# A change to a kernel

A Trainium2 kernel in Tile. Each change is traced through the code before it is run; then its result is given, and at the end why.

## The inputs

From the reference program:

~~~python
kernel_name = 'mk_flamingo_gated_d1_seqx_r8_f94d82'
~~~

The reference program's inputs, by name, type and shape:

~~~text
x: float32 [64, 128, 128]
ctx_1024: float32 [64, 77, 128]
g_xattn: float32 [1]
g_ffn: float32 [1]
L0_xattn_Wk: float32 [128, 128]
L0_xattn_Wq: float32 [128, 128]
L0_xattn_Wv: float32 [128, 128]
L0_ffn_sim_matrix: float32 [128, 16]
L0_ffn_gates: float32 [16]
L0_ffn_q_proj: float32 [16, 128, 128]
L0_ffn_k_proj: float32 [16, 128, 128]
L0_ffn_v_proj: float32 [16, 128, 128]
L0_ffn_o_proj: float32 [16, 128, 128]
~~~

## The kernel

This version passes the check below. Parts that the changes do not touch are left out, as marked.

~~~python
import math
import numpy as np
from contextlib import ExitStack
import concourse.bass as bass
import concourse.tile as tile
from concourse import mybir
from concourse.masks import make_identity
from concourse._compat import with_exitstack
F32 = mybir.dt.float32
BF16 = mybir.dt.bfloat16
I32 = mybir.dt.int32
AF = mybir.ActivationFunctionType
ALU = mybir.AluOpType
AX = mybir.AxisListType
LN_EPS = 1e-5
NORM_EPS = 1e-12
@with_exitstack
def gated_xattn_moe_kernel(
    ctx: ExitStack,
    tc: tile.TileContext,
    x: bass.AP,
    cx: bass.AP,
# ... lines 23 to 34 left out
):
    nc = tc.nc
    B, T, C = x.shape
    S = cx.shape[1]
    E = sim.shape[1]
    P = 128
    assert T == P and C == P and S <= P
    G = 4
    NG = B // G
    NT = G * T
    RB = 8
    assert RB * E == P
    PAIRS = [
        tuple(int(e, 16) for e in pair)
# ... lines 49 to 56 left out
    NPAIR = len(PAIRS)
    NTILE = B * T // P
    NFIX = 2 * NTILE
    NMORE = 104
    HALF = NTILE // 2
    SPARE = HALF - 1
    def grown(k):
        if k == 0:
            return 0, 0
        spread = 6 + 0.3 * k
        return max(0, math.ceil(1.44 * k - spread)), math.floor(1.44 * k + spread)
    def tiles_at(j):
        at = [t for t in range(HALF) if grown(t)[0] <= j < grown(t + 1)[1]]
        for k in range(HALF, 0, -1):
            if NMORE - grown(k)[1] <= j < NMORE - grown(k - 1)[0]:
                at.append(NTILE - k)
        if grown(HALF)[0] <= j < NMORE - grown(HALF)[0]:
            at.append(SPARE)
        return min(at), max(at)
    assert sorted(PAIRS) == [(a, b) for a in range(E) for b in range(a + 1, E)]
    NI = 256
    LIFT = 1024.0
    assert LIFT > G * T
    NOFF = 5
    NB = 16
    assert NFIX + NMORE <= NI and NFIX == P
    ROW = C + E
    SROW = ROW + 8
    SCALE = 1.0 / math.sqrt(C)
    LATER = mybir.DependencyInfo(mybir.DependencyClass.NoSync, mybir.DependencyReason.DATA)
    FP16 = mybir.dt.float16
    SYNC = mybir.DependencyInfo(mybir.DependencyClass.Sync, mybir.DependencyReason.DATA)
    IN_RANGE = "made on the chip from counts that add up to the number of tokens"
    const = ctx.enter_context(tc.tile_pool(name="const", bufs=1))
    dram = ctx.enter_context(tc.tile_pool(name="dram", bufs=1, space=bass.MemoryType.DRAM))
    xrow = dram.tile([B * T, ROW], F32, tag="xrow", name="xrow")
    qkvrow = dram.tile([B * T, 3 * C], F32, tag="qkvrow", name="qkvrow")
    orow = dram.tile([B * T, C], F32, tag="orow", name="orow")
    ident = const.tile([P, P], F32, tag="ident", name="ident")
    make_identity(nc, ident)
    WST = 4 * C
    w_all = const.tile([P, E, WST], F32, tag="w_all", name="w_all")
    w_flat = w_all.rearrange("p e c -> p (e c)")
    SLOT = {"q": 0, "k": 1, "v": 2, "o": 3}
    def proj(n, e):
        return w_all[:, e, SLOT[n] * C : (SLOT[n] + 1) * C]
    tg_x = const.tile([P, 1], F32, tag="tg_x", name="tg_x")
    tg_f = const.tile([P, 1], F32, tag="tg_f", name="tg_f")
    std = const.tile([P, B], F32, tag="std", name="std")
    flag = const.tile([1, 1], I32, tag="flag", name="flag")
    def softmax(small, psc, ex, n, scale=None, many=G, scaled=False):
        nm = small.tile([P, G], F32, tag="nm", name=f"nm_{n}")[:, :many]
        nc.vector.tensor_reduce(nm, psc, AX.X, ALU.max, negate=True)
# ... lines 110 to 113 left out
        sums = small.tile([P, G], F32, tag="sums", name=f"sums_{n}")[:, :many]
# ... lines 115 to 124 left out
    def transposed(bank, pool, src, rows, cols, tag, n, copy=None, many=G, later=None):
        pt = bank(f"pt_{tag}_{n}")
        for j in range(many):
            made = nc.tensor.transpose(
                pt[:cols, j * rows : (j + 1) * rows],
                src[:, j, :],
                ident[:rows, :rows],
            )
            if later is not None and j == 0:
                tc.add_manual_dep(made.ins, later.ins.name, LATER, reason="between stages")
        dst = pool.tile([cols, G * rows], F32, tag=tag, name=f"{tag}_{n}")
        (copy or nc.scalar.copy)(dst[:, : many * rows], pt[:cols, : many * rows])
        return dst
    def between(bank, n, old, kind):
        unused = bank("unused")
        for k in range(n):
            new = nc.tensor.matmul(unused[:, :P], ident, ident, start=True, stop=True)
            if k == 0:
                tc.add_manual_dep(new.ins, old.ins.name, kind, reason="between stages")
            else:
                tc.add_manual_dep(new.ins, done.ins.name, LATER, reason="between stages")
            done = new
        return done
    def by_batch(rows, b0, n, lo, hi):
        return rows[b0 * T : (b0 + n) * T, lo:hi].rearrange("(b t) c -> t b c", t=T)
    def in_steps(streams, at_once=1):
        running, step = [], 0
        while streams or running:
            for _ in range(at_once if step == 0 else 1):
                if streams:
                    running.append(streams.pop(0))
            for s in list(running):
                if next(s, "done") == "done":
                    running.remove(s)
            step += 1
    @with_exitstack
    def first_stage(ctx, keep, begun):
        con = ctx.enter_context(tc.tile_pool(name="con_a", bufs=1))
        io = ctx.enter_context(tc.tile_pool(name="io", bufs=8))
        rows = ctx.enter_context(tc.tile_pool(name="rows", bufs=5))
        work = ctx.enter_context(tc.tile_pool(name="work", bufs=3))
        small = ctx.enter_context(tc.tile_pool(name="small", bufs=6))
        route_p = ctx.enter_context(tc.tile_pool(name="route", bufs=2))
        ps = ctx.enter_context(tc.tile_pool(name="ps_a", bufs=8, space=bass.MemoryType.PSUM))
        def c(tag, shape, dtype=F32):
            return con.tile(shape, dtype, tag=tag, name=tag)
        def bank(name, dtype=F32):
            return ps.tile([P, 512 if dtype == F32 else 1024], dtype, tag="tmp", name=name)
        def iota(name, shape, pattern, base, mult, dtype=F32):
            raw = c(f"{name}_i", shape, I32)
            nc.gpsimd.iota(raw, pattern=pattern, base=base, channel_multiplier=mult)
            done = c(name, shape, dtype)
            nc.gpsimd.tensor_copy(done, raw)
            return done
        def load(g):
            xt = io.tile([P, G, ROW], F32, tag="xt", name=f"xt_{g}")
            nc.sync.dma_start(xt[:, :, 0:C], x[g * G : (g + 1) * G].rearrange("b t c -> t b c"))
            ct = io.tile([S, G, C], F32, tag="ct", bufs=4, name=f"ct_{g}")
            nc.sync.dma_start(ct, cx[g * G : (g + 1) * G].rearrange("b s c -> s b c"))
            return xt, ct
# ... lines 185 to 193 left out
        loaded = {g: load(g) for g in range(3)}
        mhalf = c("mhalf", [P, 2 * RB])
# ... lines 196 to 232 left out
        def routing_constants():
            rank = iota("rank", [P, E], [[-1, E]], E, 0)
            identb = c("identb", [P, P], BF16)
            nc.gpsimd.tensor_copy(identb, ident)
            onesb = c("onesb", [P, P], BF16)
            nc.gpsimd.memset(onesb, 1.0)
            below = keep.tile([P, P], F32, tag="below", name="below")
            nc.gpsimd.affine_select(
                below,
                ones,
                pattern=[[1, P]],
                compare_op=ALU.is_gt,
                fill=0.0,
                base=0,
                channel_multiplier=-1,
            )
            belowb = keep.tile([P, P], BF16, tag="belowb", name="belowb")
            nc.gpsimd.tensor_copy(belowb, below)
            made["below"] = below
            made["lifted"] = c("lifted", [P, P], BF16)
            nc.vector.scalar_tensor_tensor(
                made["lifted"], ident, LIFT, below, ALU.mult, ALU.add
            )
            return rank, identb, onesb, belowb
        def pair_constants():
            table = np.zeros((NPAIR, E), np.float32)
            for n, (a, b) in enumerate(PAIRS):
                table[n, [a, b]] = 1.0
            wide = np.zeros((RB, E, RB, NPAIR), np.float32)
            for j in range(RB):
                wide[j, :, j, :] = table.T
            tables = (table, wide.reshape(P, RB * NPAIR))
            member = keep.tile([NPAIR, E], BF16, tag="member", name="member")
            members = c("members", [P, RB, NPAIR], BF16)
            for to, rows in zip((member, members.rearrange("p b n -> p (b n)")), tables):
                held = nc.inline_tensor(rows.astype(mybir.dt.np(BF16)), name=f"pairs_{len(rows)}")
                nc.scalar.dma_start(to, held.ap())
            tiles = np.arange(NTILE)
            before_t = (tiles[:, None] < tiles).astype(np.float32)
            before_t[:, HALF:] = np.where(tiles[:, None] >= tiles[HALF:], -1.0, 0.0)
            sums_t = np.ones((NTILE, NTILE + 1), np.float32)
            sums_t[:, :HALF] = tiles[:, None] <= tiles[:HALF]
            sums_t[:, HALF:NTILE] = tiles[:, None] >= tiles[HALF:]
            table = np.zeros((P, 4), np.float32)
            for t in range(NTILE):
                table[[t, NTILE + t], 0] = t + 1
                table[[t, NTILE + t], 1] = NFIX - 2 - 3 * t + (0 if t < HALF else NFIX + NMORE)
                k = t + 1 if t < HALF else NTILE - t
                lo, hi = grown(k)
                table[t, 2:] = -2 * k - (lo + hi) / 2, ((hi - lo) / 2 + 0.25) ** 2
            table[NTILE, 2:] = -NFIX - NMORE / 2, (NMORE / 2 + 0.25) ** 2
            spread = keep.tile([NTILE, 3 * NTILE + 1], BF16, tag="spread", name="spread")
            limits = const.tile([P, 4], F32, tag="limits", name="limits")
            wide = np.concatenate([before_t, before_t, sums_t], 1)
            for to, rows in ((spread, wide.astype(mybir.dt.np(BF16))), (limits, table)):
                nc.scalar.dma_start(to, nc.inline_tensor(rows, name=f"tiles_{rows.shape[1]}").ap())
            tok, b = np.arange(P)[:, None], np.arange(B)[None, :]
            t0 = np.repeat(T * np.arange(NTILE)[None, :], P, 0) - (P / 2 - 0.5)
            rest = (SPARE * C, SPARE * 3 * C, SPARE * SROW, 0, SPARE * SROW + ROW)
            last = np.zeros((P, 1))
            last[:NOFF, 0] = rest
            rounds = np.repeat(T * NB * np.arange(B // NB)[None, :] - 1, P, 0)
            wide = np.concatenate([tok + T * (b % NB) + 1, t0, t0 + T, rounds, last], 1)
            facts = const.tile([P, wide.shape[1]], F32, tag="facts", name="facts")
            whole = np.repeat(np.concatenate([np.arange(P) - (P / 2 - 0.5), T * np.arange(NTILE)])[None, :], P, 0)
            whole_h = keep.tile([P, P + NTILE], FP16, tag="whole", name="whole")
            half, t_no = np.arange(P)[:, None] // NTILE, np.arange(P)[:, None] % NTILE - SPARE
            two = np.arange(E // 2)[None, :]
            parts = np.zeros((P, 3, E // 2, NOFF))
            parts[:, 0, :, 0] = C * t_no
            parts[:, 0, :, 1] = 3 * C * t_no
            for o in (2, 4):
                parts[:, 0, :, o] = 128 * t_no
                parts[:, 1, :, o] = (SROW - 128) * t_no
            parts[:, 0, :, 3] = WST * (2 * two + half)
            parts[:, 2, :, 4] = 2 * two + half - E
            more = np.concatenate(
                [np.repeat(np.arange(1, NI + 1)[None, :], P, 0), parts.reshape(P, -1)], 1
            )
            items_b = const.tile([P, more.shape[1]], BF16, tag="items_b", name="items_b")
            for to, rows in ((facts, wide), (whole_h, whole), (items_b, more)):
                rows = rows.astype(mybir.dt.np(to.dtype))
                nc.scalar.dma_start(to, nc.inline_tensor(rows, name=f"facts_{rows.shape[1]}").ap())
            return member, members, spread, limits, facts, whole_h, items_b
        within = keep.tile([P, B], F32, tag="within", name="within")
        pairT = keep.tile([NPAIR, B * T], BF16, tag="pairT", name="pairT")
        in_group = keep.tile([NPAIR, NG], F32, tag="in_group", name="in_group")
        before = keep.tile([NPAIR, NG + 1], F32, tag="before", name="before")
        nc.gpsimd.memset(before[:, 0:1], 0.0)
        active = keep.tile([P, B], F32, tag="active", name="active")
        def statistics(st, src):
            for j in range(G):
                nc.vector.bn_stats(st[:, j, :], src[:, j, 0:C])
        def variance(st, n, nb, more=0.0):
            d, cv = (
                small.tile([P, RB], F32, tag=t, name=f"{t}_{n}")[:, 0:nb] for t in ("apart", "cv")
            )
            st = st[:, 0:nb, :]
            nc.vector.tensor_tensor(d, st[:, :, 1], st[:, :, 4], ALU.subtract)
            nc.vector.tensor_tensor(cv, st[:, :, 2], st[:, :, 5], ALU.add)
            nc.vector.scalar_tensor_tensor(d, d, C / 4.0, d, ALU.mult, ALU.mult)
            nc.vector.scalar_tensor_tensor(cv, cv, more, d, ALU.add, ALU.add)
            return cv
        def centre_weights(e):
            pc = bank(f"pc_{e}")
            at = w_all[:, e, 0 : 3 * C]
            nc.tensor.matmul(pc[:, : 3 * C], centre, at, start=True, stop=True)
            nc.scalar.copy(at, pc[:, : 3 * C])
        made = {"pairs": pair_constants()}
        WEIGHTS_AT = {3: ("q", q_proj), 5: ("k", k_proj), 7: ("v", v_proj), 9: ("o", o_proj)}
        unit_of = [(g // 2, g % 2, 2) for g in range(NG - 2)]
        unit_of += [(NG // 2 - 1, 0, 1), (NG // 2, 0, 1)]
        def group(g):
            u, h, n = unit_of[g]
            b_u, nb = (g - h) * G, n * G
            xt, ct = loaded.pop(g)
            if g + 3 < NG:
                loaded[g + 3] = load(g + 3)
            if g in WEIGHTS_AT:
                which, src = WEIGHTS_AT[g]
                nc.sync.dma_start(
                    w_all[:, :, SLOT[which] * C : (SLOT[which] + 1) * C], src.rearrange("e c h -> c e h")
                )
            xT = transposed(bank, work, xt[:, :, 0:C], P, C, "xT", g)
            ctT = transposed(bank, work, ct, S, C, "ctT", g)
            if h == 0:
                st = small.tile([P, RB, nc.vector.BN_STATS_DIM], F32, tag="st", name=f"st_x_{u}")
                statistics(st[:, 0:G, :], xt)
            if g == 0:
                made["route"] = routing_constants()
            yield
            if h == 0:
                if n > 1:
                    statistics(st[:, G:nb, :], loaded[g + 1][0])
                rs_u = variance(st, f"x_{u}", nb, C * LN_EPS)
                nc.gpsimd.tensor_tensor(rs_u, rs_u, mhalf[:, 0:nb], ALU.pow)
                made[u] = (
                    rows.tile([P, RB, ROW], F32, tag="xr", name=f"xr_{u}"),
                    small.tile([P, RB, nc.vector.BN_STATS_DIM], F32, tag="st2", name=f"st2_{u}"),
                    rs_u,
                )
            xr, st2, rs_u = made[u]
            mine = slice(h * G, (h + 1) * G)
            rs = rs_u[:, mine]
            pk = bank(f"pk_{g}")
            nc.tensor.matmul(pk[:, : G * S], qk, ctT, start=True, stop=True)
            keysT = keys[g % 3]
            nc.scalar.copy(keysT[:, :, :S], pk[:, : G * S].rearrange("p (b s) -> p b s", b=G))
            vals = work.tile([S, G, ROW], F32, tag="vals", bufs=5, name=f"vals_{g}")
            for k in range(0, G, 2):
                pv = bank(f"pv_{g}_{k}")[:S, : 2 * ROW].rearrange("s (b c) -> s b c", b=2)
                for j in range(2):
                    nc.tensor.matmul(
# ... lines 386 to 403 left out
            ex = work.tile([P, G, S], F32, tag="ex", name=f"ex_{g}")
# ... lines 405 to 408 left out
            gsum = small.tile([P, G], F32, tag="gsum", name=f"gsum_{g}")
# ... lines 410 to 431 left out
            yield
            statistics(st2[:, mine, :], x1)
            if g >= NG - E // 4:
                for e in range(4):
                    centre_weights((g - NG + E // 4) * 4 + e)
            if h + 1 < n:
                return
            del made[u]
            xr = xr[:, 0:nb, :]
            cv = variance(st2, f"f_{u}", nb)
            rstd, rn, var, big = (
                small.tile([P, RB], F32, tag=t, name=f"{t}_{u}")[:, 0:nb]
                for t in ("rstd", "rn", "var", "big")
            )
            nc.vector.tensor_scalar(var, cv, 1.0 / C, LN_EPS, ALU.mult, ALU.add)
            nc.vector.scalar_tensor_tensor(big, var, NORM_EPS * NORM_EPS, cv, ALU.mult, ALU.max)
            nc.gpsimd.tensor_tensor(rn, big, mhalf[:, 0:nb], ALU.pow)
            yield
            yield
            rank, identb, onesb, belowb = made["route"]
            full = [P, nb, E]
            def t3(tag, dtype=F32):
                return route_p.tile([P, RB, E], dtype, tag=tag, name=f"{tag}_{u}")[:, 0:nb, :]
            def t2(tag):
                return route_p.tile([P, RB], F32, tag=tag, name=f"{tag}_{u}")[:, 0:nb]
            def over_experts(a):
                return a[:, :, None].to_broadcast(full)
            def over_batches(a):
                return a[:, None, :].to_broadcast(full)
            lg = t3("lg")
            read = nc.vector.tensor_tensor(lg, xr[:, :, C:ROW], over_experts(rn), ALU.mult)
            tc.add_manual_dep(read.ins, made["att"].ins.name, LATER, reason="power takes long")
            power = nc.gpsimd.tensor_tensor(rstd, var, mhalf[:, 0:nb], ALU.pow)
            tc.add_manual_dep(power.ins, read.ins.name, SYNC, reason="wanted later")
            nc.gpsimd.tensor_tensor(std[:, b_u : b_u + nb], var, rstd, ALU.mult)
            nc.vector.tensor_tensor(lg, lg, over_batches(gate_sb), ALU.subtract)
            w = t3("w")
            nc.scalar.activation(w, lg, AF.Exp)
            picked = []
            left = lg
            top = None
            for i in range(2):
                m = t2(f"m{i}")
                nc.vector.tensor_reduce(m, left, AX.X, ALU.max)
                if i == 0:
                    top = m
                at = t3(f"at{i}")
                nc.vector.tensor_tensor(at, left, over_experts(m), ALU.is_equal)
                nc.vector.tensor_tensor(at, at, over_batches(rank), ALU.mult)
                first = t2(f"first{i}")
                nc.vector.tensor_reduce(first, at, AX.X, ALU.max)
                one = t3(f"one{i}")
                nc.vector.tensor_tensor(one, over_batches(rank), over_experts(first), ALU.is_equal)
                picked.append(one)
                if i == 0:
                    left = t3("left")
                    nc.vector.scalar_tensor_tensor(left, one, -1e30, lg, ALU.mult, ALU.add)
            two = t3("two", BF16)
            nc.vector.tensor_add(two, picked[0], picked[1])
            yield
            members = made["pairs"][1]
            pt = bank(f"pt_two_{u}", BF16)
            nc.tensor.transpose(pt[: nb * E, :P], two.rearrange("p b e -> p (b e)"), identb)
            twoT = work.tile([P, P], BF16, tag="twoT", name=f"twoT_{u}")[: nb * E, :]
            nc.scalar.copy(twoT, pt[: nb * E, :P])
            none = t2("none")
            nc.vector.tensor_scalar(none, top, 0.0, None, ALU.is_le)
            mask = t3("mask")
            nc.vector.tensor_tensor(mask, two, over_experts(none), ALU.mult)
            nc.vector.scalar_tensor_tensor(mask, lg, 0.0, mask, ALU.is_gt, ALU.max)
            nc.vector.tensor_reduce(active[:, b_u : b_u + nb], mask, AX.X, ALU.add)
            nc.vector.scalar_tensor_tensor(w, w, 1.0, mask, ALU.max, ALU.mult)
            tot = t2("tot")
            nc.vector.tensor_reduce(tot, w, AX.X, ALU.add)
            nc.vector.reciprocal(tot, tot)
            nc.vector.tensor_mul(tot, tot, rstd)
            nc.vector.tensor_tensor(xr[:, :, C:ROW], w, over_experts(tot), ALU.mult)
            nc.sync.dma_start(by_batch(xrow, b_u, nb, 0, ROW), xr)
            yield
            at = work.tile([P, RB, NPAIR], BF16, tag="at", bufs=2, name=f"at_{u}")
            for k in range(n):
                gg = g - h + k
                po = bank(f"po_{gg}")[:, : G * NPAIR]
                nc.tensor.matmul(
                    po, twoT, members[: nb * E, k * G : (k + 1) * G, :], start=True, stop=True
                )
                nc.scalar.activation(
                    at[:, k * G : (k + 1) * G, :].rearrange("p b n -> p (b n)"),
                    po,
                    AF.Relu,
                    bias=minus1,
                )
                pp = bank(f"pp_{gg}")
                for j in range(G):
                    nc.tensor.matmul(
                        pp[:NPAIR, j * P : (j + 1) * P],
                        members[: nb * E, k * G + j, :],
                        twoT,
                        start=True,
                        stop=True,
                    )
                nc.scalar.activation(
                    pairT[:, gg * NT : (gg + 1) * NT],
                    pp[:NPAIR, :],
                    AF.Relu,
                    bias=minus1[:NPAIR],
                    accum_out=in_group[:, gg : gg + 1],
                )
                nc.gpsimd.tensor_tensor(
                    before[:, gg + 1 : gg + 2],
                    before[:, gg : gg + 1],
                    in_group[:, gg : gg + 1],
                    ALU.add,
                )
            yield
            for k in range(n):
                b0 = b_u + k * G
                mine = at[:, k * G : (k + 1) * G, :]
                pr = bank(f"pr_{b0}")[:, : G * NPAIR].rearrange("p (b n) -> p b n", b=G)
                nc.tensor.matmul(pr, made["lifted"], mine, start=True, stop=False)
                for j in range(G - 1):
                    left = G - 1 - j
                    nc.tensor.matmul(
                        pr[:, j + 1 :, :],
                        onesb,
                        mine[:, j : j + 1, :].to_broadcast([P, left, NPAIR]),
                        start=False,
                        stop=(left == 1),
                    )
                nc.vector.tensor_reduce(within[:, b0 : b0 + G], pr, AX.X, ALU.max)
        in_steps([group(g) for g in range(NG)])
        most = small.tile([P, 1], F32, tag="most", name="most")
        nc.vector.tensor_reduce(most, active, AX.X, ALU.max)
        pm = bank("pm")
        nc.tensor.transpose(pm[:1, :P], most, ident)
        most1 = keep.tile([1, 1], F32, tag="most1", name="most1")
        nc.vector.tensor_reduce(most1, pm[:1, :P], AX.X, ALU.max)
        begun.update(
            most1=most1,
            within=within, pairT=pairT, before=before, belowb=belowb_of(made), pairs=made["pairs"], below=made["below"], keep=keep
        )
    def belowb_of(made):
        return made["route"][3]
    @with_exitstack
    def order(ctx, begun, place_i, source, ahead):
        within, pairT, before, belowb, below, keep = (
            begun[n] for n in ("within", "pairT", "before", "belowb", "below", "keep")
        )
        member, _, spread, limits, facts, whole, items_b = begun["pairs"]
# ... lines 581 to 583 left out
        sp = ctx.enter_context(tc.tile_pool(name="order", bufs=1))
        ps = ctx.enter_context(tc.tile_pool(name="ps_o", bufs=1, space=bass.MemoryType.PSUM))
        def t(tag, shape, dtype=F32):
            return keep.tile(shape, dtype, tag=tag, name=tag)
        def bank(tag):
            return ps.tile([P, 512], F32, tag=tag, name=tag)
        MID, COARSE = P / 2 - 0.5, 1.5 * 2.0**30
        num = before[:, NG : NG + 1]
        po = bank("po")
# ... lines 593 to 631 left out
        met = const.tile([P, E], F32, tag="met", name="met")
# ... lines 633 to 638 left out
        pr = bank("pr")
# ... lines 640 to 658 left out
        at_lo = sp.tile([P, B, P], FP16, tag="at_lo", name="at_lo")
        at_hi = sp.tile([P, B, NTILE], FP16, tag="at_hi", name="at_hi")
        at_id = sp.tile([P, B, NTILE], FP16, tag="at_id", name="at_id")
        K = 8
        for b0 in range(0, B, K):
# ... lines 664 to 686 left out
        R = [P, B // NB, NTILE]
# ... lines 688 to 697 left out
    def list_items(sp, bank, ahead, met, limits, facts, items_b, items):
        def t(tag, shape, dtype=F32):
            return sp.tile(shape, dtype, tag=tag, name=tag)
        rest_off = facts[:NOFF, 3 * B + B // NB :]
        H = E // 2
# ... lines 703 to 710 left out
        for half in range(2):
# ... lines 712 to 722 left out
        for k in range(H):
            is_nth = sp.tile([P, NI], BF16, tag="is_nth", bufs=3, name=f"is_nth_{k}")
# ... lines 725 to 736 left out
    LOADS = 8
    class Offsets:
        def __init__(self, engine, items, row, first, step=0, start=0, beyond=0):
            self.engine, self.items, self.row, self.first = engine, items, row, first
            self.step, self.start, self.end = step, start, start + beyond
            self.most = (E - 1) * WST if row == 3 else (NTILE - 1) * step + self.end
        def of(self, i):
            if i % LOADS == 0:
                at = self.first + i
                _, self.values = nc.values_load_multi_w_load_instructions(
                    self.items[self.row : self.row + 1, at : at + LOADS],
                    engines=(self.engine.engine,),
                    min_val=0,
                    max_val=self.most,
                    skip_runtime_bounds_check_because=IN_RANGE,
                )
            return self.values[i % LOADS]
        def tile_of(self, i):
            lo, hi = tiles_at(i) if self.first == NFIX else (i, i)
            return nc.s_assert_within(
                self.of(i),
                lo * self.step + self.start,
                hi * self.step + self.end,
                skip_runtime_bounds_check_because=IN_RANGE,
            )
    def in_turn(ready, fixed, more, store, writes, ahead):
# ... lines 763 to 771 left out
        def do(lo, hi, is_shared, item):
            nonlocal known, last, shared, run
            while known < min(hi + ahead, NTILE):
                ready(known)
                known += 1
            item()
            last, shared, run = (lo, hi), is_shared, 0 if is_shared else run + 1
# ... lines 779 to 812 left out
        assert stored == NTILE
    def apart(made, new):
        for old in made:
            tc.declare_no_dep(new.ins, old.ins, reason="other rows")
        made.append(new)
    def behind(read, written):
        for s in written:
            tc.add_manual_dep(read.ins, s.ins.name, SYNC, reason="rows from all over")
    @with_exitstack
    def project(ctx, source, items, given, xg, acc):
        xt_pool = ctx.enter_context(tc.tile_pool(name="xt_b", bufs=1))
        slots = ctx.enter_context(tc.tile_pool(name="slots", bufs=8))
        ps = ctx.enter_context(tc.tile_pool(name="ps_b", bufs=8, space=bass.MemoryType.PSUM))
        xT = xt_pool.tile([P, NTILE * P], F32, tag="xT", name="xT")
        nc.vector.memset(xg.rearrange("p (t c) -> p t c", c=SROW)[:, :, ROW:], 0.0)
        def fetch(t):
            nc.gpsimd.indirect_dma_start(
                xg[:, t * SROW : t * SROW + ROW],
                None,
                xrow,
                bass.IndirectOffsetOnAxis(ap=source[:, t : t + 1], axis=0),
            )
        def ready(t):
            pt = ps.tile([P, 512], F32, tag="tmp", name=f"ptx_{t}")
            nc.tensor.transpose(pt[:, :P], xg[:, t * SROW : t * SROW + C], ident)
            nc.scalar.copy(xT[:, t * P : (t + 1) * P], pt[:, :P])
        made = []
        def store(t):
            apart(
                made,
                nc.gpsimd.indirect_dma_start(
                    qkvrow,
                    bass.IndirectOffsetOnAxis(ap=source[:, t : t + 1], axis=0),
                    acc[:, t * 3 * C : (t + 1) * 3 * C],
                    None,
                ),
            )
            if t + LEAD < NTILE:
                fetch(t + LEAD)
# ... lines 852 to 855 left out
        LEAD = 36
        for t in range(LEAD):
            fetch(t)
        def bank(name):
            return ps.tile([P, 512], F32, tag="tmp", name=name)
        list_items(xt_pool, bank, *given, items)
        def weighted(name, slot, w, s, there, add):
            py = ps.tile([P, 512], F32, tag="tmp", name=name)
            products.append(nc.tensor.matmul(
                py[:, : 3 * C], slot, w_flat[:, bass.ds(w, 3 * C)], start=True, stop=True
            ))
            scale = xg[:, bass.ds(s, 1)]
            if add:
                nc.vector.scalar_tensor_tensor(
                    there, py[:, : 3 * C], scale, there, ALU.mult, ALU.add
                )
            else:
                nc.vector.tensor_scalar(there, py[:, : 3 * C], scale, None, ALU.mult)
        def fixed(t, k):
            weighted(
                f"py_{t}_{k}",
                xT[:, t * P : (t + 1) * P],
                at_w[k].of(t),
                at_s[k].tile_of(t),
                acc[:, t * 3 * C : (t + 1) * 3 * C],
                k > 0,
            )
        def more(i):
            slot = slots.tile([P, P], F32, tag="slot", name=f"slot_{i}")
            nc.scalar.copy(slot, xT[:, bass.ds(at_x.tile_of(i), P)])
            there = acc[:, bass.ds(at_acc.tile_of(i), 3 * C)]
            weighted(f"pm_{i}", slot, at_w[2].of(i), at_s[2].tile_of(i), there, True)
# ... lines 888 to 891 left out
    def attend(ctx, place_i, stored, last_product, acc):
        io = ctx.enter_context(tc.tile_pool(name="io_c", bufs=5))
        work = ctx.enter_context(tc.tile_pool(name="work_c", bufs=3))
        small = ctx.enter_context(tc.tile_pool(name="small_c", bufs=4))
        ps = ctx.enter_context(tc.tile_pool(name="ps_c", bufs=8, space=bass.MemoryType.PSUM))
        def bank(name):
            return ps.tile([P, 512], F32, tag="tmp", name=name)
# ... lines 899 to 901 left out
        def load(g):
            b0, n = starts[g], sizes[g]
            qkv = acc[:, b0 * 3 * C : (b0 + n) * 3 * C].rearrange("p (b c) -> p b c", b=n)
            queue = nc.scalar if g == 1 else nc.sync
            behind(queue.dma_start(qkv, by_batch(qkvrow, b0, n, 0, 3 * C)), stored)
            return qkv
        loaded = {g: load(g) for g in range(5)}
        made = []
        idle = between(bank, 42, last_product, LATER)
        def group(g):
            b0, n = starts[g], sizes[g]
            qkv = loaded.pop(g)
            if g + 5 < len(sizes):
                loaded[g + 5] = load(g + 5)
            scale = lambda to, at: nc.scalar.mul(to, at, SCALE)
            qT = transposed(
                bank, work, qkv[:, :, 0:C], P, C, "qT", g, copy=scale, many=n,
                later=idle if g == 0 else None,
            )
            kT = transposed(
                bank, work, qkv[:, :, C : 2 * C], P, C, "kT", g, copy=nc.vector.tensor_copy, many=n
            )
            yield
            psc = bank(f"psc2_{g}").rearrange("p (b s) -> p b s", s=P)[:, :n, :]
            for j in range(n):
                nc.tensor.matmul(
                    psc[:, j, :],
                    qT[:, j * P : (j + 1) * P],
                    kT[:, j * P : (j + 1) * P],
                    start=True,
                    stop=True,
                )
            ex = work.tile([P, G, T], F32, tag="ex2", name=f"ex2_{g}")[:, :n, :]
            sums = softmax(small, psc, ex, f"f_{g}", many=n, scaled=True)
            yield
            gsum = small.tile([P, G], F32, tag="gsum2", name=f"gsum2_{g}")[:, :n]
            nc.vector.reciprocal(gsum, sums)
            nc.vector.scalar_tensor_tensor(
                gsum, gsum, tg_f, std[:, b0 : b0 + n], ALU.mult, ALU.mult
            )
            exT = transposed(bank, work, ex, P, P, "ex2T", g, many=n)
            yield
            po = bank(f"po_{g}").rearrange("p (b c) -> p b c", c=C)[:, :n, :]
            for j in range(n):
                nc.tensor.matmul(
                    po[:, j, :],
                    exT[:, j * P : (j + 1) * P],
                    qkv[:, j, 2 * C : 3 * C],
                    start=True,
                    stop=True,
                )
            o = io.tile([P, G, C], F32, tag="o", name=f"o_{g}")
            nc.vector.tensor_tensor(
                o[:, :n, :], po, gsum[:, :, None].to_broadcast([P, n, C]), ALU.mult
            )
            for j in range(n):
                b = b0 + j
                apart(
                    made,
                    nc.gpsimd.indirect_dma_start(
                        orow,
                        bass.IndirectOffsetOnAxis(ap=place_i[:, b : b + 1], axis=0),
                        o[:, j, :],
                        None,
                    ),
                )
# ... lines 968 to 970 left out
    def output(ctx, source, items, xg, scattered, acc):
        io = ctx.enter_context(tc.tile_pool(name="io_d", bufs=6))
        slots = ctx.enter_context(tc.tile_pool(name="slots_d", bufs=8))
        ps = ctx.enter_context(tc.tile_pool(name="ps_d", bufs=8, space=bass.MemoryType.PSUM))
# ... lines 975 to 978 left out
        def bank(name):
            return ps.tile([P, 512], F32, tag="tmp", name=name)
        idle = between(bank, 18, scattered[-4], SYNC)
        def fetch(t):
            n = sizes[t]
            og = io.tile([P, G, C], F32, tag="og", name=f"og_{t}")[:, :n, :]
            queue = nc.scalar if t == 1 else nc.sync
            behind(queue.dma_start(og, by_batch(orow, t, n, 0, C)), scattered)
            pt = bank(f"pto_{t}")
            for j in range(n):
                new = nc.tensor.transpose(pt[:, j * P : (j + 1) * P], og[:, j, :], ident)
                if t == 0:
                    tc.add_manual_dep(new.ins, idle.ins.name, LATER, reason="between stages")
            nc.scalar.copy(oT[:, t * P : (t + n) * P], pt[:, : n * P])
        made = []
        def store(t):
            apart(
                made,
                nc.gpsimd.indirect_dma_start(
                    rows_out,
                    bass.IndirectOffsetOnAxis(ap=source[:, t : t + 1], axis=0),
                    xg[:, t * SROW : t * SROW + C],
                    None,
                ),
            )
# ... lines 1004 to 1007 left out
        def ready(t):
            if t in sizes:
                fetch(t)
        def weighted(name, slot, w, s, there):
            py = ps.tile([P, 512], F32, tag="tmp", name=name)
            nc.tensor.matmul(
                py[:, :C], slot, w_flat[:, 3 * C :][:, bass.ds(w, C)], start=True, stop=True
            )
            scale = xg[:, bass.ds(s, 1)]
            nc.vector.scalar_tensor_tensor(there, py[:, :C], scale, there, ALU.mult, ALU.add)
        def fixed(t, k):
            there = xg[:, t * SROW : t * SROW + C]
            weighted(
                f"pz_{t}_{k}", oT[:, t * P : (t + 1) * P], at_w[k].of(t), at_s[k].tile_of(t), there
            )
        def more(i):
            slot = slots.tile([P, P], F32, tag="slot", name=f"slot_{i}")
            nc.scalar.copy(slot, oT[:, bass.ds(at_x.tile_of(i), P)])
            there = xg[:, bass.ds(at_acc.tile_of(i), C)]
            weighted(f"pn_{i}", slot, at_w[2].of(i), at_s[2].tile_of(i), there)
        in_turn(ready, fixed, more, store, False, 3)
    @with_exitstack
    def dense(ctx):
        io = ctx.enter_context(tc.tile_pool(name="io_f", bufs=2))
        work = ctx.enter_context(tc.tile_pool(name="work_f", bufs=1))
        small = ctx.enter_context(tc.tile_pool(name="small_f", bufs=2))
        scaled = ctx.enter_context(tc.tile_pool(name="scaled", bufs=4))
        wide = ctx.enter_context(tc.tile_pool(name="wide", bufs=1))
        rows = ctx.enter_context(
            tc.tile_pool(name="rows_f", bufs=2, space=bass.MemoryType.DRAM)
        )
        ps_acc = ctx.enter_context(
            tc.tile_pool(name="ps_acc", bufs=4, space=bass.MemoryType.PSUM)
        )
        ps = ctx.enter_context(tc.tile_pool(name="ps_f", bufs=4, space=bass.MemoryType.PSUM))
        def bank(name):
            return ps.tile([P, 512], F32, tag="tmp", name=name)
        for g in range(NG):
            xw = io.tile([P, G, ROW], F32, tag="xw", name=f"xw_{g}")
# ... lines 1047 to 1050 left out
            row = rows.tile([E, NT], F32, tag="row", name=f"row_{g}")
            nc.sync.dma_start(row, wT)
            wb = wide.tile([P, E, NT], F32, tag="wb", name=f"wb_{g}")
# ... lines 1054 to 1057 left out
            acc = {n: ps_acc.tile([P, NT], F32, tag="acc", name=f"acc_{n}_{g}") for n in "qkv"}
            for e in range(E):
                xs = scaled.tile([P, NT], F32, tag="xs", name=f"xs_{g}_{e}")
# ... lines 1061 to 1066 left out
            for n in "qkv":
                qkvT[n] = work.tile([P, G, T], F32, tag=f"{n}Td", name=f"{n}Td_{g}")
# ... lines 1069 to 1075 left out
            ex = work.tile([P, G, T], F32, tag="ex3", name=f"ex3_{g}")
            sums = softmax(small, psc, ex, f"d_{g}")
            gsum = small.tile([P, G], F32, tag="gsum3", name=f"gsum3_{g}")
# ... lines 1079 to 1092 left out
            oT = work.tile([P, NT], F32, tag="oTd", name=f"oTd_{g}")
            nc.scalar.copy(oT, po)
            acc_o = ps_acc.tile([P, NT], F32, tag="acc", name=f"acc_o_{g}")
            for e in range(E):
                zs = scaled.tile([P, NT], F32, tag="xs", name=f"zs_{g}_{e}")
# ... lines 1098 to 1101 left out
            yT = work.tile([P, G, T], F32, tag="yTd", name=f"yTd_{g}")
# ... lines 1103 to 1116 left out
    place_i = const.tile([P, B], I32, tag="place_i", name="place_i")
    source = const.tile([P, NTILE], I32, tag="source", name="source")
    items = const.tile([NOFF, NI], I32, tag="items", name="items")
    ahead = const.tile([P, E + 1], F32, tag="ahead", name="ahead")
    begun = {}
    with tc.tile_pool(name="keep_a", bufs=1) as keep:
        first_stage(keep, begun)
        acc_pool = ctx.enter_context(tc.tile_pool(name="acc", bufs=1, side="right"))
        acc = acc_pool.tile([P, NTILE * 3 * C], F32, tag="acc", name="acc")
# ... lines 1126 to 1132 left out
    with tc.If(most_active < 3) as sparse:
        with tc.tile_pool(name="ordered", bufs=1) as ordered:
            xg = ordered.tile([P, NTILE * SROW], F32, tag="xg", name="xg")
# ... lines 1136 to 1142 left out
_INS = [
# ... lines 1144 to 1157 left out
_OUTS = [((64, 128, 128), "float32")]
def kernel(**inputs):
# ... lines 1160 to 1166 left out
    for name in _INS:
        a = _np.ascontiguousarray(inputs[name])
        arrays[f"in_{name}_dram"] = a
        args.append(nc.dram_tensor(f"in_{name}_dram", a.shape, _mybir.dt.from_np(a.dtype), kind="ExternalInput").ap())
    for i, (shape, dtype) in enumerate(_OUTS):
        dt = _mybir.dt.from_np(_np.dtype(dtype))
        args.append(nc.dram_tensor(f"out_{i}_dram", shape, dt, kind="ExternalOutput").ap())
# ... lines 1174 to 1179 left out
~~~

## The check

Each version is built for the chip and then run in the instruction-level simulator with its race detector on. The run must end, and the outputs must be finite and agree with the reference within bounds. A version can fail by a data race, a semaphore race, a deadlock, NaN or inf, wrong values, a read of memory that it has not written, or a refusal by the build. The simulator fills memory that was never written with NaN and refuses most reads of bytes that still belong to an earlier tile. Tile gives a tile its slot at its first write; tiles of one tag take their slots in the order in which the code first writes them, while other ready work may be reordered; a deadlock over slots is found when the kernel is built. The race detector takes semaphore waits and drains, with what follows from them, as order. Queue order serves between TensorE's matmuls and transposes, except in the row-tile case below; on another engine it does not order a compute instruction's write after an earlier compute instruction's read, whatever the distance. It also counts as data races, when nothing orders them, two engines on one PSUM bank and 32-partition quadrant, reads included; two matmuls from different row tiles of one tiling mode into one bank and quadrant; and two Pool instructions in which different Q7 cores both read or both write the same 16 partitions, the cores being counted from each operand's start partition. A wait on an engine's compute instruction covers its earlier compute instructions. Most reads of SBUF or PSUM bytes last written under another tensor's name are refused, padding included.

## Change 1, to the kernel above

~~~diff
--- before.py
+++ after.py
@@ -44,6 +44,9 @@
     NT = G * T
     RB = 8
     assert RB * E == P
+    UNITS = (2, 4, 4, 3, 2, 1)
+    assert sum(UNITS) == NG and all(n >= m - 1 for m, n in zip(UNITS, UNITS[1:]))
+    MOST = max(UNITS) * G
     PAIRS = [
         tuple(int(e, 16) for e in pair)
         for pair in (
@@ -161,7 +164,7 @@
     def first_stage(ctx, keep, begun):
         con = ctx.enter_context(tc.tile_pool(name="con_a", bufs=1))
         io = ctx.enter_context(tc.tile_pool(name="io", bufs=8))
-        rows = ctx.enter_context(tc.tile_pool(name="rows", bufs=5))
+        rows = ctx.enter_context(tc.tile_pool(name="rows", bufs=3))
         work = ctx.enter_context(tc.tile_pool(name="work", bufs=3))
         small = ctx.enter_context(tc.tile_pool(name="small", bufs=6))
         route_p = ctx.enter_context(tc.tile_pool(name="route", bufs=2))
@@ -325,7 +328,7 @@
                 nc.vector.bn_stats(st[:, j, :], src[:, j, 0:C])
         def variance(st, n, nb, more=0.0):
             d, cv = (
-                small.tile([P, RB], F32, tag=t, name=f"{t}_{n}")[:, 0:nb] for t in ("apart", "cv")
+                small.tile([P, MOST], F32, tag=t, name=f"{t}_{n}")[:, 0:nb] for t in ("apart", "cv")
             )
             st = st[:, 0:nb, :]
             nc.vector.tensor_tensor(d, st[:, :, 1], st[:, :, 4], ALU.subtract)
@@ -340,8 +343,32 @@
             nc.scalar.copy(at, pc[:, : 3 * C])
         made = {"pairs": pair_constants()}
         WEIGHTS_AT = {3: ("q", q_proj), 5: ("k", k_proj), 7: ("v", v_proj), 9: ("o", o_proj)}
-        unit_of = [(g // 2, g % 2, 2) for g in range(NG - 2)]
-        unit_of += [(NG // 2 - 1, 0, 1), (NG // 2, 0, 1)]
+        unit_of = [(u, h, n) for u, n in enumerate(UNITS) for h in range(n)]
+        x_st = {}
+        def begin_x(k):
+            p, half = k // 2, k % 2
+            if half == 0:
+                x_st[p] = small.tile([P, RB, nc.vector.BN_STATS_DIM], F32, tag="st", name=f"st_x_{p}")
+            statistics(x_st[p][:, half * G : (half + 1) * G, :], (loaded.get(k) or taken)[0])
+            if half == 1:
+                rs = variance(x_st.pop(p), f"x_{p}", RB, C * LN_EPS)
+                nc.gpsimd.tensor_tensor(rs, rs, mhalf[:, 0:RB], ALU.pow)
+                made["x", p] = rs
+        def ranks(b0, mine):
+            pr = bank(f"pr_{b0}")[:, : G * NPAIR].rearrange("p (b n) -> p b n", b=G)
+            nc.tensor.matmul(pr, made["lifted"], mine, start=True, stop=False)
+            for j in range(G - 1):
+                left = G - 1 - j
+                nc.tensor.matmul(
+                    pr[:, j + 1 :, :],
+                    made["route"][2],
+                    mine[:, j : j + 1, :].to_broadcast([P, left, NPAIR]),
+                    start=False,
+                    stop=(left == 1),
+                )
+            nc.vector.tensor_reduce(within[:, b0 : b0 + G], pr, AX.X, ALU.max)
+        taken = []
+        X_AHEAD = 1
         def group(g):
             u, h, n = unit_of[g]
             b_u, nb = (g - h) * G, n * G
@@ -355,25 +382,24 @@
                 )
             xT = transposed(bank, work, xt[:, :, 0:C], P, C, "xT", g)
             ctT = transposed(bank, work, ct, S, C, "ctT", g)
+            if g == 0:
+                taken[:] = [xt]
+                begin_x(0)
+                made["route"] = routing_constants()
+            elif g + X_AHEAD < NG:
+                begin_x(g + X_AHEAD)
+            yield
+            if g == 0:
+                for k in range(1, 1 + X_AHEAD):
+                    begin_x(k)
             if h == 0:
-                st = small.tile([P, RB, nc.vector.BN_STATS_DIM], F32, tag="st", name=f"st_x_{u}")
-                statistics(st[:, 0:G, :], xt)
-            if g == 0:
-                made["route"] = routing_constants()
-            yield
-            if h == 0:
-                if n > 1:
-                    statistics(st[:, G:nb, :], loaded[g + 1][0])
-                rs_u = variance(st, f"x_{u}", nb, C * LN_EPS)
-                nc.gpsimd.tensor_tensor(rs_u, rs_u, mhalf[:, 0:nb], ALU.pow)
                 made[u] = (
-                    rows.tile([P, RB, ROW], F32, tag="xr", name=f"xr_{u}"),
-                    small.tile([P, RB, nc.vector.BN_STATS_DIM], F32, tag="st2", name=f"st2_{u}"),
-                    rs_u,
-                )
-            xr, st2, rs_u = made[u]
+                    rows.tile([P, MOST, ROW], F32, tag="xr", name=f"xr_{u}"),
+                    small.tile([P, MOST, nc.vector.BN_STATS_DIM], F32, tag="st2", bufs=3, name=f"st2_{u}"),
+                )
+            xr, st2 = made[u]
             mine = slice(h * G, (h + 1) * G)
-            rs = rs_u[:, mine]
+            rs = made["x", g // 2][:, (g % 2) * G : (g % 2 + 1) * G]
             pk = bank(f"pk_{g}")
             nc.tensor.matmul(pk[:, : G * S], qk, ctT, start=True, stop=True)
             keysT = keys[g % 3]
@@ -440,7 +466,7 @@
             xr = xr[:, 0:nb, :]
             cv = variance(st2, f"f_{u}", nb)
             rstd, rn, var, big = (
-                small.tile([P, RB], F32, tag=t, name=f"{t}_{u}")[:, 0:nb]
+                small.tile([P, MOST], F32, tag=t, bufs=3, name=f"{t}_{u}")[:, 0:nb]
                 for t in ("rstd", "rn", "var", "big")
             )
             nc.vector.tensor_scalar(var, cv, 1.0 / C, LN_EPS, ALU.mult, ALU.add)
@@ -451,9 +477,9 @@
             rank, identb, onesb, belowb = made["route"]
             full = [P, nb, E]
             def t3(tag, dtype=F32):
-                return route_p.tile([P, RB, E], dtype, tag=tag, name=f"{tag}_{u}")[:, 0:nb, :]
+                return route_p.tile([P, MOST, E], dtype, tag=tag, name=f"{tag}_{u}")[:, 0:nb, :]
             def t2(tag):
-                return route_p.tile([P, RB], F32, tag=tag, name=f"{tag}_{u}")[:, 0:nb]
+                return route_p.tile([P, MOST], F32, tag=tag, name=f"{tag}_{u}")[:, 0:nb]
             def over_experts(a):
                 return a[:, :, None].to_broadcast(full)
             def over_batches(a):
@@ -477,6 +503,7 @@
                     top = m
                 at = t3(f"at{i}")
                 nc.vector.tensor_tensor(at, left, over_experts(m), ALU.is_equal)
+                yield
                 nc.vector.tensor_tensor(at, at, over_batches(rank), ALU.mult)
                 first = t2(f"first{i}")
                 nc.vector.tensor_reduce(first, at, AX.X, ALU.max)
@@ -490,10 +517,13 @@
             nc.vector.tensor_add(two, picked[0], picked[1])
             yield
             members = made["pairs"][1]
-            pt = bank(f"pt_two_{u}", BF16)
-            nc.tensor.transpose(pt[: nb * E, :P], two.rearrange("p b e -> p (b e)"), identb)
-            twoT = work.tile([P, P], BF16, tag="twoT", name=f"twoT_{u}")[: nb * E, :]
-            nc.scalar.copy(twoT, pt[: nb * E, :P])
+            twoTs = []
+            for c in range(0, nb, RB):
+                m = min(RB, nb - c) * E
+                pt = bank(f"pt_two_{u}_{c}", BF16)
+                nc.tensor.transpose(pt[:m, :P], two[:, c : min(c + RB, nb), :].rearrange("p b e -> p (b e)"), identb)
+                twoTs.append(work.tile([P, P], BF16, tag="twoT", bufs=4, name=f"twoT_{u}_{c}")[:m, :])
+                nc.scalar.copy(twoTs[-1], pt[:m, :P])
             none = t2("none")
             nc.vector.tensor_scalar(none, top, 0.0, None, ALU.is_le)
             mask = t3("mask")
@@ -508,15 +538,17 @@
             nc.vector.tensor_tensor(xr[:, :, C:ROW], w, over_experts(tot), ALU.mult)
             nc.sync.dma_start(by_batch(xrow, b_u, nb, 0, ROW), xr)
             yield
-            at = work.tile([P, RB, NPAIR], BF16, tag="at", bufs=2, name=f"at_{u}")
             for k in range(n):
                 gg = g - h + k
+                at = work.tile([P, G, NPAIR], BF16, tag="at", bufs=4, name=f"at_{gg}")
+                twoT = twoTs[k * G // RB]
+                on, k0 = twoT.shape[0], k * G % RB
                 po = bank(f"po_{gg}")[:, : G * NPAIR]
                 nc.tensor.matmul(
-                    po, twoT, members[: nb * E, k * G : (k + 1) * G, :], start=True, stop=True
+                    po, twoT, members[:on, k0 : k0 + G, :], start=True, stop=True
                 )
                 nc.scalar.activation(
-                    at[:, k * G : (k + 1) * G, :].rearrange("p b n -> p (b n)"),
+                    at.rearrange("p b n -> p (b n)"),
                     po,
                     AF.Relu,
                     bias=minus1,
@@ -525,7 +557,7 @@
                 for j in range(G):
                     nc.tensor.matmul(
                         pp[:NPAIR, j * P : (j + 1) * P],
-                        members[: nb * E, k * G + j, :],
+                        members[:on, k0 + j, :],
                         twoT,
                         start=True,
                         stop=True,
@@ -543,22 +575,11 @@
                     in_group[:, gg : gg + 1],
                     ALU.add,
                 )
-            yield
-            for k in range(n):
-                b0 = b_u + k * G
-                mine = at[:, k * G : (k + 1) * G, :]
-                pr = bank(f"pr_{b0}")[:, : G * NPAIR].rearrange("p (b n) -> p b n", b=G)
-                nc.tensor.matmul(pr, made["lifted"], mine, start=True, stop=False)
-                for j in range(G - 1):
-                    left = G - 1 - j
-                    nc.tensor.matmul(
-                        pr[:, j + 1 :, :],
-                        onesb,
-                        mine[:, j : j + 1, :].to_broadcast([P, left, NPAIR]),
-                        start=False,
-                        stop=(left == 1),
-                    )
-                nc.vector.tensor_reduce(within[:, b0 : b0 + G], pr, AX.X, ALU.max)
+                if k > 0:
+                    ranks(b_u + (k - 1) * G, before_at)
+                before_at = at
+                yield
+            ranks(b_u + (n - 1) * G, at)
         in_steps([group(g) for g in range(NG)])
         most = small.tile([P, 1], F32, tag="most", name="most")
         nc.vector.tensor_reduce(most, active, AX.X, ALU.max)
@@ -847,14 +868,11 @@
                     None,
                 ),
             )
-            if t + LEAD < NTILE:
-                fetch(t + LEAD)
         at_x = Offsets(nc.scalar, items, 0, NFIX, P)
         at_acc = Offsets(nc.vector, items, 1, NFIX, 3 * C)
         at_w = [Offsets(nc.tensor, items, 3, first) for first in (0, NTILE, NFIX)]
         at_s = [Offsets(nc.vector, items, 4, first, SROW, C, E) for first in (0, NTILE, NFIX)]
-        LEAD = 36
-        for t in range(LEAD):
+        for t in range(NTILE):
             fetch(t)
         def bank(name):
             return ps.tile([P, 512], F32, tag="tmp", name=name)
~~~

### Trace

1. The hunks in order.
- `UNITS`/`MOST`: new constants, MOST = 16.
- `rows` pool: bufs 5 to 3.
- `variance`: `apart` and `cv` widen to 16.
- `unit_of` is rebuilt. New `begin_x`, `ranks`, `taken` and `X_AHEAD` touch tags `st` and `cv` and the `pr` banks.
- `group` start: x statistics move to `begin_x`. `xr` is [P,16,144], `st2` has bufs=3, and `rs` comes from `made["x", g // 2]`.
- `rstd`, `rn`, `var`, `big`: width 16, bufs 3. Route tiles: width 16.
- One more `yield` per pick. `twoT` is in chunks, bufs 4. `at` is per group, bufs 4. There is one step per k, and `ranks` runs one step late.
- `project`: `LEAD` goes and all 64 fetches are issued first.

2. Constants. B=64, E=16, NG=16, RB=8. `UNITS` (2,4,4,3,2,1) sums to 16; 4>=1, 4>=3, 3>=3, 2>=2, 1>=1, so both asserts hold. Unit starts are 0,2,6,10,13,15 and ends are 1,5,9,12,14,15. Does `mhalf[:, 0:nb]` reach nb=16? `mhalf = c("mhalf", [P, 2 * RB])` is 16 wide, so it fits exactly.

3. `begin_x` by hand.
- g=0, first segment: `loaded.pop(0)` has run, so `loaded.get(0)` is None and `taken[0]` is xt_0. Second segment: `begin_x(1)`. In that step `in_steps` runs group 0 before group 1, so `loaded[1]` is still there; half is 1 and `made["x",0]` is set before `rs`.
- g=2: `begin_x(3)` in the first segment sets `made["x",1]` before that group's `rs`.
- g=13 calls `begin_x(14)`, g=14 calls `begin_x(15)`, and g=15 skips because 16 < 16 is false.

Each `st` half is written before `variance` reads all 8 columns. The tuple key cannot meet the integer `made[u]`.

4. Slots of `cv`, bufs 6. `cv_x_p` now starts one step sooner for p >= 1 and lives until group 2p+1 is done with `rs`. Some reads of `rs` are in left-out lines. About three pairs are live together, plus short-lived `cv_f_u` tiles. Nothing that frees an older pair needs a newer one, so no cycle appears.

5. Slots of `xr`, bufs 3, the tightest cut. Let s be the segment that fills xr; the exact line is left out. The unit's last group does lg at s+3, the second pick at s+4 and s+5, and the tail with `nc.sync.dma_start(by_batch(xrow, ...), xr)` at s+6.
- xr_0 is last read at step 1+s+6 = s+7; xr_3 is first written at s+10.
- xr_1: s+11 against xr_4 at s+13.
- xr_2: 9+6 = s+15 against xr_5 at s+15, the same step; group 9 stands before group 15 in `running`, so the read is traced first.

Were the first write a segment earlier, would it hang? The DMA of xr_2 depends on group 9's chain and not on group 15, so the slot still comes free.

6. Slots of `route`, bufs 2. lg_u lives from end+s+3 to end+s+6. lg_4 starts at s+17 and lg_2 ends at s+15. lg_5 starts at s+18 and lg_3 ends at s+18, with group 12 traced before group 15. `w` and `m0` follow the same numbers. `rstd`, bufs 3: rstd_5 at s+18 against rstd_2's last read at s+15. `st2`: st2_3 is written at s+11 against st2_0's read at s+2. All in order.

7. `twoT`. nb=16 gives two chunks of 128 rows; nb=12 gives 128 and then min(8,4)*16 = 64; nb=4 gives 64. For k=2 of unit 3: `twoTs[8 // 8]`, on=64, k0=0, `members[:64, 0:4, :]`. Rows j*16+e of `members` hold only block j, so the product matches the old one, at 480 columns within a bank. K=64 starts at partition 0, and every output tile has its own bank. Nine tiles use four slots: the fifth (step s+15) takes unit 0's, finished at s+9. The eighth (s+20) takes unit 2's first chunk, last used at s+17. The ninth (s+21) takes the second, last used at s+19.

8. Local names. `for c in range(0, nb, RB)` makes `c` local to `group`. Does `group` call `c(...)` for a tile? No printed line does; `routing_constants` and `pair_constants` have their own scope. Some of `group` is left out. `m` is reassigned only after the picks have used it.

9. The `before` chain: `before[:, gg + 1 : gg + 2]` reads `before[:, gg : gg + 1]`, so gg must be traced in rising order or a column not yet written is read. Group k runs at end+s+7+k. Unit 0: s+8, 9. Unit 1: s+12 to 15. Unit 2: s+16 to 19. Unit 3: s+19 to 21; at s+19 group 9 (gg=9) goes before group 12 (gg=10). Unit 4: s+21, 22; at s+21 gg=12 goes before gg=13. Unit 5: s+22, after gg=14. All sixteen rise, as the second assert intends.

10. `at` and `ranks`. at_gg is written in one step and read by `ranks` in the next. At s+21 the live ones are gg=11, 12 and 13, three of four slots. At s+22 `ranks` of gg=12 is traced first, then gg=14, `ranks` of gg=13, and gg=15. The last k is ranked after the final `yield`, so every column of `within` is written. `pr` starts with `start=True` over all 480 columns and accumulates in its own bank; `made["route"][2]` is `onesb`.

11. The dependency on `made["att"]`. `read` is scheduled behind an instruction traced earlier; its line is left out. Even if it writes xr of a later unit, it needs the slot of a unit older than the one reading, so no ring closes.

12. Space. Growth: xr 27648 − 23040 = 4608; route 8·512·2 + 256·2 + 6·32·2 = 9088; `apart` and `cv` 384; `twoT` 256; `at`, `st2` and the four statistics tiles 0. That is about 14 KiB per partition. The visible pools (`w_all` 32 KiB, `pairT` 16 KiB, io 26 KiB, rows 27 KiB, route 18 KiB and work) leave room below the roughly 208 KiB the Trainium skill gives as usable, though some tiles are left out and the total cannot be formed. `acc` opens after `first_stage` closes.

13. `project`. Each `fetch(t)` writes its own columns t*152 to +144 of `xg`, and `ready(t)` reads them. All 64 fetches now precede every `ready(t)` in code, so no read comes before its write. The memset covers only columns from ROW. `LEAD` is in no other printed line; the `in_turn` call is left out. The fetches read `xrow` and the stores write `qkvrow`, so the move drops no wait.

14. Weighing. No fault was reached. The riskiest new accesses are the reads of `before[:, gg : gg + 1]` and the reuse of xr_2's slot by xr_5; the first closes with the assert over `UNITS`, the second with the order of `running`. The remaining risk is space and the unseen lines. The forecast is that the version passes.

Verdict before the run: it passes the check (chance of passing: 80 in 100).

### Result

The version passed the check.

## Why change 1 passed

A near version read memory that it had not written, or went out of bounds:

~~~text
RuntimeError: Attempt to read data for sbuf tensor before_170 (id: 44) accessed memory that's uninitialized
~~~

From that version to this one:

~~~diff
--- before.py
+++ after.py
@@ -46,5 +46,5 @@
     assert RB * E == P
     UNITS = (2, 4, 4, 3, 2, 1)
-    assert sum(UNITS) == NG
+    assert sum(UNITS) == NG and all(n >= m - 1 for m, n in zip(UNITS, UNITS[1:]))
     MOST = max(UNITS) * G
     PAIRS = [
@@ -504,6 +504,5 @@
                 at = t3(f"at{i}")
                 nc.vector.tensor_tensor(at, left, over_experts(m), ALU.is_equal)
-                if n > 1:
-                    yield
+                yield
                 nc.vector.tensor_tensor(at, at, over_batches(rank), ALU.mult)
                 first = t2(f"first{i}")
~~~

Groups are traced in lock step, and each reads its neighbour's sum: `before[:, gg + 1 : gg + 2]` is computed from `before[:, gg : gg + 1]`. So `gg` must be traced in rising order, although units of different length now route at different times. Let s be the segment that fills `xr`. Unit `u` then reaches its k-th add at step end+s+7+k, where end is its last group. With (2, 4, 4, 3, 2, 1), unit 4 (end 14) adds `gg` 13 and 14 at s+21 and s+22, and unit 5 (end 15) adds 15 at s+22, after group 14 in `running`.

The plain `yield` after `ALU.is_equal` keeps this. In the near version it stood under `if n > 1:`, so unit 5, the only one with n = 1, skipped two yields and added at s+20. It would read column 15 before `gg` 14 writes it at s+22; the message names `before_170` as uninitialized. It does not name the column, so that pairing is likely.

The other differing line, the assert, does not make the difference: the near version has the same tuple, which satisfies it. The rule, that unwritten memory may as a rule not be read, comes from the check and the message; the order comes from the code.

On a chip. No chip run of this version is shown, and a pass in the simulator leaves that open.

The trace in hindsight. Step 9 decided it: its sixteen step numbers recount correctly, including unit 5 at s+22 behind group 14.

Step 14 is incomplete where it says "the first closes with the assert over `UNITS`". The near version has the same (2, 4, 4, 3, 2, 1), which meets that inequality, and still failed; the inequality gives the rising order only while every unit passes the same number of yields before its adds, which the unconditional `yield` keeps, and with the order of `running` for equal steps. Step 1 lists that yield, but no step asks what a conditional one would do.

Steps 5, 6, 7, 10 and 12 recount correctly, 14336 bytes of growth included. Steps 4, 8, 11, 12 and 13 lean on left-out lines. The pass settles the doubts about space and slots for this build.

To carry over. When generators run in lock step and one reads a running sum that another writes, count the yields on every path for each unit size, the shortest last unit above all, and check that the adds are still traced in rising order.
